# A change to a kernel

A Trainium2 kernel in raw Bass. Each change is traced through the code before it is run; then its result is given, and at the end why.

## The inputs

From the reference program:

~~~python
kernel_name = 'mk_metaformer_d1_conv_nchw384_r2_755444'
~~~

The reference program's inputs, by name, type and shape:

~~~text
x: float32 [16, 192, 32, 32]
L0_conv_weight: float32 [192, 1, 7, 7]
L0_ffn_W1: float32 [768, 192]
L0_ffn_b1: float32 [768]
L0_ffn_W2: float32 [192, 768]
L0_ffn_b2: float32 [192]
~~~

## The kernel

This version passes the check below.

~~~python
import concourse.bass as bass
from concourse import mybir
from contextlib import ExitStack
F32 = mybir.dt.float32
F16 = mybir.dt.float16
ALU = mybir.AluOpType
ACT = mybir.ActivationFunctionType
AX = mybir.AxisListType
RMAX = bass.bass_isa.ReduceOp.max
P = 128
B, C, H, W = 16, 192, 32, 32
PIX = H * W
HID = 4 * C
KS, PAD = 7, 3
GROUPS = 5
C1 = C - P
PAIRS = B // 2
CHUNKS = (2, 3, 3)
FIRST = (0, CHUNKS[0], CHUNKS[0] + CHUNKS[1])
QW = 32
HALF = PIX // 2
QTR = HALF // 2
HROWS = H // 2
TILES = B
JOBS = 2 * TILES
TW = 3 * HALF
NST = 3 * HROWS
DEV = 4
CUN = 4
UNITS = 32 // CUN
SLOT0 = (2 * CHUNKS[0] + 3, 2 * (CHUNKS[0] + CHUNKS[1]) + 3, TILES + 2 * CHUNKS[0])
SLOTF = TILES + 2 * (CHUNKS[0] + CHUNKS[1])
WITH = tuple(z - a for a, z in zip(SLOT0, SLOT0[1:] + (SLOTF,)))
PW = 3 * PIX
XSC, WSC = 16.0, 256.0
QB, QEPS = 128.0, 1e-5
CLIP = 127.99999237060547
HSC = 256.0
MT = HID // P
MH = MT // 2
RP1 = HID // GROUPS // 3
RP2 = C // GROUPS
FT = (B // GROUPS * GROUPS) * 2
GT = FT // GROUPS
LAST = FT - GT
OW = HALF + QTR
YR, Y2R = 8, 8
LAGA = GT
LAG2 = LAGA + 1
LAGE = LAG2 + 1
LAGF = LAGE + GT
LEAD = 2
RW = 64
PREP = 3 + 2 + MT
KP = 2 * KS
def build(nc, x, cw, w1, b1, w2, b2, out):
    ctx = ExitStack()
    with ctx:
        arena = ctx.enter_context(nc.sbuf_tensor("arena", [P, 51712], F32))
        def view(at, words, dt=F32):
            v = arena[:, at:at + words]
            return v if dt == F32 else v.bitcast(dt)
        def sb(name, shape, dt=F32):
            return ctx.enter_context(nc.sbuf_tensor(name, shape, dt))
        def sem(name):
            return ctx.enter_context(nc.semaphore(name))
        ker_d = nc.dram_tensor("ker_d", (C // 2, RW, 2 * KP), F16).ap()
        band_d = nc.dram_tensor("band_d", (C // 2, QW, QW * 2 * KP), F16).ap()
        wt_d = nc.dram_tensor("wt_d", (P, 2 * HID + MT * C), F16).ap()
        x1_d = nc.dram_tensor("x1_d", (B, C, PIX), F32).ap()
        tn_d = nc.dram_tensor("tn_d", (B, C, PIX), F32).ap()
        R0 = DEV * TW
        R1 = R0 + CHUNKS[0] * PW
        R3 = R1 + max(CHUNKS[:2]) * PW
        R2 = R3 + CHUNKS[2] * PW
        A2 = R2 + max(CHUNKS[1:]) * PW
        A3 = A2 + 2 * 2 * 2 * QW * 4 * KP // 2
        assert A3 + 3 * TW == 51712
        def split_pairs(at, pairs):
            return [view(at + e * pairs * PW // 2, pairs * PW // 2, F16)
                    .rearrange("p (k s h i) -> p k s h i", k=pairs, s=3, h=H) for e in range(2)]
        XC = [view(a, k * PW).rearrange("p (k s n) -> p k s n", k=k, s=3)
              for a, k in zip((R0, R1, R2), CHUNKS)]
        XN = [split_pairs(a, k) for a, k in zip((R1, R2, R3), CHUNKS)]
        BD = view(A2, A3 - A2, F16).rearrange("p (g r c j k) -> p g r c j k", g=2, r=2, c=P, j=2)
        STG = view(A3, 3 * TW).rearrange("p (r s n) -> p r s n", r=3, s=3)
        DV = view(0, DEV * TW).rearrange("p (r s n) -> p r s n", r=DEV, s=3)
        w1f = view(R3, GROUPS * 3 * C).rearrange("p (g n) -> p g n", g=GROUPS)
        at = R3 + GROUPS * 3 * C
        w1s = view(at, GROUPS * 3 * C // 2, F16).rearrange("p (g r c) -> p g r c", g=GROUPS, r=3)
        at += GROUPS * 3 * C // 2
        w2f = view(at, GROUPS * HID).rearrange("p (g n) -> p g n", g=GROUPS)
        at += GROUPS * HID
        w2s = view(at, GROUPS * HID // 2, F16).rearrange("p (g m f) -> p g m f", g=GROUPS, m=MT)
        at += GROUPS * HID // 2
        kraw = view(at, 98)[0:C // 2].rearrange("p (s a b) -> p s a b", s=2, a=KS)
        kacc = view(at + 98, 98)[0:C // 2].rearrange("p (s a b) -> p s a b", s=2, a=KS)
        kpad = view(at + 196, 896, F16)[0:C // 2].rearrange("p (t s k) -> p t s k", t=RW, s=2)
        ones = view(at + 1092, P)
        assert at + 1220 <= A2
        WTN = 2 * HID + MT * C
        at = A2
        def weights(v):
            return (v[:, 0:HID], v[:, HID:2 * HID], v[:, 2 * HID:WTN].rearrange("p (m c) -> p m c", m=MT))
        wtb = view(R3, WTN // 2, F16)
        W1P, W1Q, W2P = weights(wtb)
        TAW = view(at, 2 * HALF).rearrange("p (r n) -> p r n", r=2)
        TA = view(at, 2 * HALF, F16).rearrange("p (r n) -> p r n", r=2)
        at += 2 * HALF
        TB = view(at, 2 * (HALF + 1), F16).rearrange("p (r n) -> p r n", r=2)
        at += 2 * (HALF + 1) + 2
        HI = view(at, MT * HALF, F16).rearrange("p (r m n) -> p r m n", r=2, m=MT)
        at += MT * HALF
        WT = view(at, WTN // 2, F16)
        W1A, W1B, W2T = weights(WT)
        at += WTN // 2
        assert at <= A3
        Y = view(R0, YR * MT * HALF).rearrange("p (r m n) -> p r m n", r=YR, m=MT)
        assert R0 + YR * MT * HALF == R2
        Y2 = view(R2, Y2R * OW).rearrange("p (r n) -> p r n", r=Y2R)
        XO = view(R2 + Y2R * OW, 2 * OW).rearrange("p (r n) -> p r n", r=2)
        assert (Y2R + 2) * OW <= A2 - R2
        assert LAST % YR == 0 and GT == YR - 2 and GT * OW <= 2 * MT * HALF
        SPARE = view(R0 + GT * MT * HALF, GT * OW).rearrange("p (r n) -> p r n", r=GT)
        sumlo = sb("sumlo", [P, P])
        sumhi = sb("sumhi", [P, P])
        sumall = sb("sumall", [P, P])
        ident = sb("ident", [P, P], F16)
        b1s = sb("b1s", [P, MT])
        b2s = sb("b2s", [P, 2])
        eps = sb("eps", [P, 2])
        S1 = sb("S1", [P, 2, NST])
        S2 = sb("S2", [P, 2, NST])
        MU = sb("MU", [P, 2, NST])
        SD = sb("SD", [P, 2, NST])
        RS = sb("RS", [P, 2, NST])
        wsum = sb("wsum", [P, 2 * GROUPS])
        wmean = sb("wmean", [P, 2 * GROUPS])
        am = sb("am", [P, GT])
        am2 = sb("am2", [P, GT])
        gm = sb("gm", [P, 8])
        bank = [ctx.enter_context(nc.psum_tensor(f"bank{i}", [P, 512], F32)) for i in range(5)]
        sqp = ctx.enter_context(nc.psum_tensor("sqp", [P, TW], F32))
        cps = bank[0:4]
        stp = bank[4]
        m1p = bank[0:4]
        m2p = [[bank[4][:, :], sqp[:, 0:512]], [sqp[:, 512:1024], sqp[:, 1024:1536]]]
        t1a = bank[0][:, 0:480].bitcast(F16)
        t1b = bank[1][:, 0:480].bitcast(F16)
        t2 = [bank[2 + m // 3][:, (m % 3) * 96:(m % 3) * 96 + 95].bitcast(F16).rearrange("p (g q) -> p g q", g=GROUPS)
              for m in range(MT)]
        ld_w = sem("ld_w"); ld_k = sem("ld_k"); ld_b = sem("ld_b")
        ld_x = [sem(f"ld_x{i}") for i in range(3)]
        ld_band = [sem(f"ld_band{r}") for r in range(2)]
        st_ker = sem("st_ker"); st_band = sem("st_band"); st_wt = sem("st_wt"); ld_wt = sem("ld_wt")
        st_x1 = sem("st_x1"); st_tn = sem("st_tn")
        consts = sem("consts"); zeroed = sem("zeroed")
        ker_step = sem("ker_step"); bias_step = sem("bias_step")
        prep_sum = sem("prep_sum"); prep_tot = sem("prep_tot"); prep_mean = sem("prep_mean")
        prep_sign = sem("prep_sign"); prep_t = sem("prep_t"); prep_done = sem("prep_done")
        ln = {n: sem(f"ln_{n}") for n in "s1 mps mu d sq s2 vps sd r xn hi lo".split()}
        xb = sem("xb")
        xadd = sem("xadd")
        xt = sem("xt")
        tt = sem("tt")
        conv = sem("conv")
        free = [sem(f"free{i}") for i in range(4)]
        ld_ta = [sem(f"ld_ta{i}") for i in range(2)]
        ld_xo = [sem(f"ld_xo{i}") for i in range(2)]
        ld_xl = sem("ld_xl")
        st_o = [sem(f"st_o{i}") for i in range(2)]
        st_tail = sem("st_tail")
        mm1 = sem("mm1"); ev1 = sem("ev1"); mm2 = [sem("mm2a"), sem("mm2b")]; ev2 = sem("ev2")
        amx = sem("amx"); amx2 = sem("amx2")
        gmx = sem("gmx"); gall = sem("gall"); gsc_t = sem("gsc_t"); gsc = sem("gsc")
        gmx2 = sem("gmx2"); gall2 = sem("gall2"); gsc2_t = sem("gsc2_t"); gsc2 = sem("gsc2")
        gelu = sem("gelu"); hs = sem("hs"); hi2 = sem("hi2"); lo2 = sem("lo2"); lo2v = sem("lo2v")
        clipd = sem("clipd"); fin = sem("fin")
        block = ctx.enter_context(nc.Block())
        def xslab(t, dram):
            k, cols = t // 2, slice((t % 2) * HALF, (t % 2 + 1) * HALF)
            return (dram[2 * k:2 * k + 2, 0:P, cols].rearrange("b c n -> c b n"),
                    dram[2 * k, P:C, cols], dram[2 * k + 1, P:C, cols])
        def load_x(eng, t, slot):
            a, lo, hi = xslab(t, x)
            eng.dma_start(STG[:, slot, 0:2, :], a).then_inc(ld_x[slot], 16)
            eng.dma_start(STG[0:C1, slot, 2, :], lo).then_inc(ld_x[slot], 16)
            eng.dma_start(STG[C1:P, slot, 2, :], hi).then_inc(ld_x[slot], 16)
        def store_tile(eng, t, dst, slot, done):
            a, lo, hi = xslab(t, dst)
            eng.dma_start(a, STG[:, slot, 0:2, :]).then_inc(done, 16)
            eng.dma_start(lo, STG[0:C1, slot, 2, :]).then_inc(done, 16)
            eng.dma_start(hi, STG[C1:P, slot, 2, :]).then_inc(done, 16)
        def chunk_of(t):
            c = max(c for c in range(3) if t // 2 >= FIRST[c])
            return c, t // 2 - FIRST[c]
        def xtile(t):
            c, k = chunk_of(t)
            return XC[c][:, k, :, (t % 2) * HALF:(t % 2 + 1) * HALF]
        def dev(n):
            return DV[:, n % DEV]
        def source(n):
            return dev(n) if 2 * CHUNKS[0] <= n < TILES else xtile(n % TILES)
        def brings(n):
            return n >= TILES + 2 * CHUNKS[0]
        def brought(n):
            return n + 1 if n < TILES else n + 1 - 2 * CHUNKS[0]
        def slot_free(eng, n):
            if n >= DEV:
                eng.wait_ge(ln["lo"], n - DEV + 1)
        def slot(n, stages, channel=None, after=()):
            for i, (stage, lag) in enumerate(stages):
                if 0 <= n - lag < JOBS:
                    stage(n - lag)
                for j in range(CUN):
                    if channel and after[j] == i:
                        channel(j)
        def part(n, e):
            if n < TILES:
                (c, k), h0 = chunk_of(n), (n % 2) * HROWS
                return XN[c][e][:, k, :, h0:h0 + HROWS, :]
            return xtile(n - TILES).bitcast(F16).rearrange("p s (h i e) -> p s h i e", i=QW, e=2)[:, :, :, :, e]
        def rows(v):
            return v.rearrange("p s (h i) -> p s h i", i=QW)
        def per_row(v, par):
            return v[:, par, :].rearrange("p (s h) -> p s h", s=3).unsqueeze(3).to_broadcast([P, 3, HROWS, QW])
        def channel(v, i):
            return v[:, :, :, :, i:i + 1] if isinstance(i, int) else v[:, :, :, :, bass.ds(i, 1)]
        def conv_words(g, chunk, i):
            ns, pairs = 2 - g, CHUNKS[chunk]
            at = 2 * g * pairs * H
            v = XC[chunk][:, :, 2 * g:2 * g + ns, :].rearrange("p k s (h i) -> p k s h i", i=QW)
            return channel(v, i).rearrange("p k s h o -> p k (s h o)"), \
                cps[i % CUN][:, at:at + pairs * ns * H].rearrange("p (k n) -> p k n", k=pairs)
        def low_half(u):
            return Y[:, u % YR, :, :].bitcast(F16).rearrange("p m (n e) -> p m n e", e=2)[:, :, :, 0]
        def low_parts(u):
            if u < LAST:
                return (slice(0, MH), slice(MH, MT)), None
            return (slice(0, 2), slice(2, 4)), slice(4, MT)
        def result(u):
            if u < LAST:
                return XO[:, u % 2, :]
            return SPARE[:, u - LAST, :]
        def halves(dram, b, cols):
            return [dram[b, P:C, cols.start + e * QTR:cols.start + (e + 1) * QTR] for e in range(2)]
        def next_x(eng, n):
            if brings(n + 1) and n + 1 < JOBS:
                eng.wait_ge(xb, brought(n))
                load_x(eng, n + 1 - TILES, 2)
        def results(eng, n):
            if TILES <= n < JOBS:
                eng.wait_ge(xt, n - TILES + 1)
                store_tile(eng, n - TILES, x1_d, 0, st_x1)
            if TILES <= n - 4 < JOBS:
                eng.wait_ge(tt, n - TILES - 3)
                store_tile(eng, n - TILES - 4, tn_d, 1, st_tn)
        @block.sync
        def _(sp):
            sp.dma_start(kraw, cw.rearrange("(p s) o a b -> p (s o) a b", s=2)).then_inc(ld_k, 16)
            for t in range(3):
                load_x(sp, t, t)
            sp.wait_ge(ker_step, 12)
            sp.dma_start(ker_d, kpad.rearrange("p t s k -> p t (s k)")).then_inc(st_ker, 16)
            for g in range(GROUPS):
                sp.dma_start(w1f[0:RP1, g, :], w1[g * 3 * RP1:(g + 1) * 3 * RP1, :]
                             .rearrange("(p r) c -> p (r c)", r=3)).then_inc(ld_w, 16)
                sp.dma_start(w2f[0:RP2, g, :], w2[g * RP2:(g + 1) * RP2, :]).then_inc(ld_w, 16)
            sp.wait_ge(st_ker, 16)
            for n in range(4):
                m0, mn, step = n * (C // 8), C // 8, 2 * KP
                src = bass.AP(ker_d.tensor, (m0 * RW + QW - 1) * step, [[RW * step, mn], [-step, QW], [1, QW * step]])
                sp.dma_start(band_d[m0:m0 + mn, :, :], src).then_inc(st_band, 16)
            sp.dma_start(b1s[:, :], b1.rearrange("(m p) -> p m", p=P), allow_slow_non_contiguous=True).then_inc(ld_b, 16)
            sp.dma_start(b2s[:, 0:1], b2[0:P].rearrange("(p o) -> p o", o=1)).then_inc(ld_b, 16)
            for e in range(2):
                sp.dma_start(b2s[e * C1:(e + 1) * C1, 1:2], b2[P:C].rearrange("(p o) -> p o", o=1)).then_inc(ld_b, 16)
            for t in range(3, SLOT0[0] + 2):
                sp.wait_ge(xb, t - 2)
                load_x(sp, t, t % 3)
            sp.wait_ge(st_band, 64)
            sp.wait_ge(zeroed, 1)
            def load_bands(pair, r, done):
                if done is not None:
                    sp.wait_ge(conv, done)
                for q in range(4):
                    quads = band_d.rearrange("(q m) w n -> q m w n", q=C // QW)[q::4 + q % 2 - q]
                    at = slice(pair, pair + 1) if isinstance(pair, int) else bass.ds(pair, 1)
                    src = quads[0:2, at, :, :].rearrange("g o w n -> w (g o) n")
                    dst = BD[q * QW:(q + 1) * QW, :, r, q * QW:(q + 1) * QW, :, :].rearrange("p g c j k -> p g (c j k)")
                    sp.dma_start(dst, src).then_inc(ld_band[r], 16)
            for r in range(2):
                load_bands(r, r, None)
            for chunk in range(3):
                with sp.Fori(1 if chunk == 0 else 0, UNITS) as m:
                    for r in range(2):
                        load_bands(2 * m + r, r, 4 * m + 2 * r - 2 + 32 * chunk)
            def load_tokens(s):
                b, half, cols = s // 2, s % 2, slice((s % 2) * HALF, (s % 2 + 1) * HALF)
                sp.wait_ge(st_tn, 48 * (b // 2 * 2 + half + 1))
                if s >= 2:
                    sp.wait_ge(mm1, MT * (s - 1))
                sp.dma_start(TAW[:, s % 2, :], tn_d[b, 0:P, cols]).then_inc(ld_ta[s % 2], 16)
                src = tn_d[b, P:C, cols].bitcast(F16)
                sp.dma_start(TB[0:C1, s % 2, 1:1 + 2 * HALF], src).then_inc(ld_ta[s % 2], 16)
                sp.dma_start(TB[C1:P, s % 2, 0:2 * HALF], src).then_inc(ld_ta[s % 2], 16)
            def load_x1(u):
                b, half, cols = u // 2, u % 2, slice((u % 2) * HALF, (u % 2 + 1) * HALF)
                here = ld_xo[u % 2] if u < LAST else ld_xl
                sp.wait_ge(st_x1, 48 * (b // 2 * 2 + half + 1))
                if 2 <= u < LAST:
                    sp.wait_ge(st_o[u % 2], 48 * (u // 2))
                sp.dma_start(result(u)[:, 0:HALF], x1_d[b, 0:P, cols]).then_inc(here, 16)
                for e, src in enumerate(halves(x1_d, b, cols)):
                    sp.dma_start(result(u)[e * C1:(e + 1) * C1, HALF:OW], src).then_inc(here, 16)
            def store(u):
                b, cols = u // 2, slice((u % 2) * HALF, (u % 2 + 1) * HALF)
                sp.wait_ge(fin, u + 1)
                sp.dma_start(out[b, 0:P, cols], result(u)[:, 0:HALF]).then_inc(st_o[u % 2], 16)
                for e, dst in enumerate(halves(out, b, cols)):
                    sp.dma_start(dst, result(u)[e * C1:(e + 1) * C1, HALF:OW]).then_inc(st_o[u % 2], 16)
            sp.wait_ge(conv, 3 * QW)
            sp.wait_ge(st_wt, 16)
            sp.dma_start(WT, wt_d[:, :]).then_inc(ld_wt, 16)
            for s in range(-LEAD, FT + LAGF + 1):
                n = SLOTF + LEAD + s
                next_x(sp, n)
                results(sp, n)
                if 0 <= s + 2 < FT:
                    load_tokens(s + 2)
                if 0 <= s - LAGF - 1 < FT:
                    store(s - LAGF - 1)
                if s == LAST + LAG2 + 1:
                    sp.wait_ge(mm2[1], LAST)
                    for u in range(LAST, FT):
                        load_x1(u)
                if 0 <= s - LAGF + 1 < LAST:
                    if s - LAGF + 1 == 0:
                        sp.wait_ge(tt, TILES)
                    load_x1(s - LAGF + 1)
                if s == LAGF:
                    sp.wait_ge(st_x1, 48 * TILES)
                    sp.dma_start(out[B - 1, :, :], x1_d[B - 1, :, :]).then_inc(st_tail, 16)
            sp.wait_ge(st_tail, 16)
            for e in range(2):
                sp.wait_ge(st_o[e], 48 * (FT // 2))
            sp.wait_ge(st_tn, 48 * TILES)
        @block.gpsimd
        def _(pool):
            pool.memset(ident[:, :], 0.0).then_inc(consts, 1)
            pool.memset(sumlo[:, :], 0.0).then_inc(consts, 1)
            pool.memset(sumhi[:, :], 0.0).then_inc(consts, 1)
            pool.memset(sumall[:, :], 0.0).then_inc(consts, 1)
            pool.memset(ones, 1.0).then_inc(consts, 1)
            pool.memset(eps[:, 0:1], 1e-6 / (XSC * XSC)).then_inc(consts, 1)
            pool.memset(eps[:, 1:2], 1e-5 / (XSC * XSC)).then_inc(consts, 1)
            n = 7
            pool.wait_ge(consts, n)
            pool.affine_select(out=ident[:, :], in_=ident[:, :], compare_op=ALU.not_equal, fill=1.0, base=0,
                               pattern=[[-1, P]], channel_multiplier=1).then_inc(consts, 1)
            n += 1
            for q in range(4):
                for m in (sumall, sumlo if q < 2 else sumhi):
                    v = m[:, :].rearrange("p (a b) -> p a b", b=QW)
                    pool.affine_select(out=v, in_=v, compare_op=ALU.not_equal, fill=1.0, base=-q * QW,
                                       pattern=[[0, 4], [-1, QW]], channel_multiplier=1).then_inc(consts, 1)
                    n += 1
                    pool.wait_ge(consts, n)
            pool.memset(view(A2, A3 - A2), 0.0).then_inc(zeroed, 1)
            def centre(n):
                pool.wait_ge(ln["mu"], n + 1)
                slot_free(pool, n)
                pool.tensor_tensor(out=rows(dev(n)), in0=rows(source(n)), in1=per_row(MU, n % 2),
                                   op=ALU.subtract).then_inc(ln["d"], 1)
            def scale(n):
                pool.wait_ge(ln["r"], n + 1)
                v = rows(dev(n))
                pool.tensor_tensor(out=v, in0=v, in1=per_row(RS, n % 2), op=ALU.mult).then_inc(ln["xn"], 1)
            def low(n):
                if n >= TILES:
                    pool.wait_ge(ln["hi"], n + 1)
                    pool.tensor_tensor(out=part(n, 1), in0=rows(dev(n)), in1=part(n, 0),
                                       op=ALU.subtract).then_inc(ln["lo"], 1)
            stages = ((low, 3), (scale, 2), (centre, 0))
            for n in range(SLOTF):
                slot(n, stages)
            for s in range(-LEAD, FT + LAGF):
                slot(SLOTF + LEAD + s, stages)
                if 1 <= s <= FT and s % GT == 0:
                    g = s // GT - 1
                    pool.wait_ge(gmx, g + 1)
                    pool.partition_all_reduce(gm[:, 1:2], gm[:, 0:1], P, RMAX).then_inc(gall, 1)
                u = s - LAGA
                if 0 <= u < FT:
                    for e, ms in enumerate(low_parts(u)[0]):
                        pool.wait_ge(hi2, 2 * u + 1 + (ms.stop > MH))
                        pool.tensor_tensor(out=low_half(u)[:, ms, :], in0=Y[:, u % YR, ms, :],
                                           in1=HI[:, u % 2, ms, :], op=ALU.subtract).then_inc(lo2, 1)
                u = s - LAGE
                if 0 <= u < FT and u % GT == GT - 1:
                    pool.wait_ge(gmx2, u // GT + 1)
                    pool.partition_all_reduce(gm[:, 5:6], gm[:, 4:5], P, RMAX).then_inc(gall2, 1)
        @block.scalar
        def _(act):
            def stat(dst, src, func, bias=None, **kw):
                def go(o, i, lo, hi):
                    b = {} if bias is None else {"bias": bias[lo:hi, :]}
                    return act.activation(o, i, func, **b, **kw)
                go(dst[:, 0:2 * HROWS], src[:, 0:2 * HROWS], 0, P)
                go(dst[0:C1, 2 * HROWS:NST], src[0:C1, 0:HROWS], 0, C1)
                return go(dst[C1:P, 2 * HROWS:NST], src[C1:P, HROWS:2 * HROWS], C1, P)
            def mean(n):
                act.wait_ge(ln["mps"], n + 1)
                stat(MU[:, n % 2, :], stp[:, (n % 2) * 32:(n % 2) * 32 + 32], ACT.Copy, scale=1.0 / C) \
                    .then_inc(ln["mu"], 1)
            def deviation(n):
                act.wait_ge(ln["vps"], n + 1)
                p = n // TILES
                stat(SD[:, n % 2, :], stp[:, 64 + (n % 2) * 32:96 + (n % 2) * 32], ACT.Sqrt,
                     bias=eps[:, p:p + 1], scale=1.0 / (C * XSC * XSC)).then_inc(ln["sd"], 1)
            def square(n):
                act.wait_ge(ln["d"], n + 1)
                if n >= 1:
                    act.wait_ge(ln["s2"], n)
                act.activation(sqp[:, :].rearrange("p (s n) -> p s n", s=3), dev(n), ACT.Square) \
                    .then_inc(ln["sq"], 1)
            def high(n):
                act.wait_ge(ln["xn"], n + 1)
                if n == 2 * CHUNKS[0]:
                    act.wait_ge(prep_done, PREP)
                if n == 2 * (CHUNKS[0] + CHUNKS[1]):
                    act.wait_ge(st_wt, 16)
                if n >= TILES:
                    act.wait_ge(xt, n - TILES + 1)
                act.activation(part(n, 0), rows(dev(n)), ACT.Copy).then_inc(ln["hi"], 1)
            stages = ((deviation, 2), (high, 3), (square, 1), (mean, 0))
            def signs(g):
                act.activation(w1s[0:RP1, g, :, :], w1f[0:RP1, g, :].rearrange("p (r c) -> p r c", r=3), ACT.Sign,
                               bias=wmean[0:RP1, g:g + 1], scale=1.0).then_inc(prep_sign, 1)
                act.activation(w2s[0:RP2, g, :, :], w2f[0:RP2, g, :].rearrange("p (m f) -> p m f", m=MT), ACT.Sign,
                               bias=wmean[0:RP2, GROUPS + g:GROUPS + g + 1], scale=1.0).then_inc(prep_sign, 1)
            for n in range(SLOT0[0]):
                slot(n, stages)
                if n == 3:
                    act.wait_ge(prep_mean, 2)
                if 3 <= n < 6:
                    for g in range(2 * n - 6, min(2 * n - 4, GROUPS)):
                        signs(g)
            act.wait_ge(prep_done, PREP)
            act.dma_start(wt_d[:, :], wtb).then_inc(st_wt, 16)
            def fetch(n):
                if n + 2 < TILES:
                    act.wait_ge(xb, n)
                    load_x(act, n + 2, (n + 2) % 3)
                next_x(act, n)
            def keep(n):
                results(act, n)
            def evac(chunk, i):
                act.wait_ge(conv, QW * chunk + i + 1)
                for g in range(2):
                    dst, src = conv_words(g, chunk, i)
                    act.activation(dst, src, ACT.Copy, scale=1.0 / (XSC * WSC)).then_inc(free[i % CUN], 1)
            stages = ((deviation, 2), (high, 3), (square, 1), (fetch, 0), (mean, 0), (keep, 0))
            for n in range(SLOT0[0], SLOT0[1]):
                slot(n, stages)
            for chunk in (1, 2):
                for m in range(UNITS):
                    if m < WITH[chunk]:
                        slot(SLOT0[chunk] + m, stages, lambda j: evac(chunk, CUN * m + j), (0, 2, 4, 5))
                    else:
                        for j in range(CUN):
                            evac(chunk, CUN * m + j)
            def hidden(s):
                for m in range(MT):
                    c = s * MT + m
                    act.wait_ge(mm1, c + 1)
                    if m == 0 and s == 0:
                        act.wait_ge(tt, 2 * CHUNKS[0])
                    if m == 0 and s == CHUNKS[0]:
                        act.wait_ge(tt, SLOTF - TILES)
                    if m == 0 and s >= YR:
                        act.wait_ge(mm2[1], s - YR + 1)
                    act.activation(Y[:, s % YR, m, :], m1p[c % 4][:, :], ACT.Identity, bias=b1s[:, m:m + 1],
                                   scale=1.0).then_inc(ev1, 1)
            def gelus(u):
                act.wait_ge(gsc, u // GT + 1)
                act.activation(Y[:, u % YR, :, :], Y[:, u % YR, :, :], ACT.Gelu, scale=gm[:, 3:4]).then_inc(gelu, 1)
            def highs(u):
                for e in range(2):
                    ms = slice(e * MH, (e + 1) * MH)
                    act.wait_ge(hs, 2 * u + e + 1)
                    if u >= 2:
                        act.wait_ge(mm2[1], u - 1)
                    act.activation(HI[:, u % 2, ms, :], Y[:, u % YR, ms, :], ACT.Copy).then_inc(hi2, 1)
            stages = ((deviation, 2), (high, 3), (square, 1), (mean, 0))
            for s in range(-LEAD, FT + LAGF):
                slot(SLOTF + LEAD + s, stages)
                u = s - LAGA
                if 0 <= s < FT and (u < 0 or u % GT == 0):
                    hidden(s)
                if 0 <= u < FT - GT or u == FT - GT:
                    gelus(u)
                if 0 <= s < FT and not (u < 0 or u % GT == 0):
                    hidden(s)
                if FT - GT <= u < FT - 1:
                    gelus(u + 1)
                if 0 <= u < FT:
                    highs(u)
        @block.vector
        def _(dve):
            v = nc.vector
            v.memset(kpad, 0.0).then_inc(ker_step, 1)
            dve.wait_ge(ld_k, 16)
            rev = slice(None, None, -1)
            def rot(s, k):
                w = kraw[:, s, :, :]
                if k == 1:
                    return w[:, :, rev].rearrange("p a b -> p b a")
                if k == 2:
                    return w[:, rev, rev]
                return w[:, rev, :].rearrange("p a b -> p b a")
            n = 1
            for k in (1, 2, 3):
                for s in range(2):
                    v.tensor_tensor(out=kacc[:, s, :, :], in0=(kraw if k == 1 else kacc)[:, s, :, :], in1=rot(s, k),
                                    op=ALU.add).then_inc(ker_step, 1)
                n += 2
                dve.wait_ge(ker_step, n)
            v.tensor_scalar(kacc, kacc, 0.25 * WSC, None, ALU.mult).then_inc(ker_step, 1)
            dve.wait_ge(ker_step, 8)
            kr = kpad.rearrange("p t s (a e) -> p s t a e", e=2)
            t0 = QW - PAD - 1
            ends = [(kacc[:, s, :, :].rearrange("p a b -> p b a")[:, rev, :],
                     kr[:, s, t0:t0 + KS, :, 0], kr[:, s, t0:t0 + KS, :, 1]) for s in range(2)]
            for src, high, low in ends:
                v.tensor_copy(high, src).then_inc(ker_step, 1)
            dve.wait_ge(ker_step, 10)
            for src, high, low in ends:
                v.tensor_tensor(out=low, in0=src, in1=high, op=ALU.subtract).then_inc(ker_step, 1)
            def weight_sums():
                dve.wait_ge(ld_w, 160)
                v.memset(wsum[:, :], 0.0).then_inc(bias_step, 1)
                dve.wait_ge(bias_step, 1)
                v.reduce_sum(wsum[0:RP1, 0:GROUPS], w1f[0:RP1, :, :], axis=AX.X).then_inc(prep_sum, 1)
                v.reduce_sum(wsum[0:RP2, GROUPS:], w2f[0:RP2, :, :], axis=AX.X).then_inc(prep_sum, 1)
            def weight_means():
                dve.wait_ge(prep_tot, 1)
                v.tensor_scalar(wmean[:, 0:GROUPS], bank[0][:, 0:GROUPS], -1.0 / (3 * RP1 * C), None, ALU.mult) \
                    .then_inc(prep_mean, 1)
                v.tensor_scalar(wmean[:, GROUPS:], bank[0][:, GROUPS:2 * GROUPS], -1.0 / (RP2 * HID), None, ALU.mult) \
                    .then_inc(prep_mean, 1)
                dve.wait_ge(ld_b, 64)
                v.tensor_scalar(b1s[:, :], b1s[:, :], XSC, None, ALU.mult).then_inc(bias_step, 1)
                v.tensor_scalar(b2s[:, :], b2s[:, :], HSC, None, ALU.mult).then_inc(bias_step, 1)
                dve.wait_ge(bias_step, 3)
            def weight_copies():
                dve.wait_ge(prep_t, 1)
                v.memset(W1P[:, GROUPS * 3 * RP1:], 0.0).then_inc(prep_done, 1)
                v.memset(W1Q[:, GROUPS * 3 * RP1:], 0.0).then_inc(prep_done, 1)
                v.memset(W2P[:, :, GROUPS * RP2:], 0.0).then_inc(prep_done, 1)
                for dst, src in ((W1P, t1a), (W1Q, t1b)):
                    o = dst[:, 0:GROUPS * 3 * RP1].rearrange("p (g q r) -> p g r q", g=GROUPS, r=3)
                    i = src.rearrange("p (g r q) -> p g r q", g=GROUPS, r=3)[:, :, :, 0:RP1]
                    v.tensor_copy(o, i).then_inc(prep_done, 1)
                dve.wait_ge(prep_t, 2)
                for m in range(MT):
                    v.tensor_copy(W2P[:, m, 0:GROUPS * RP2].rearrange("p (g q) -> p g q", g=GROUPS),
                                  t2[m]).then_inc(prep_done, 1)
            def bring(n):
                if n < TILES:
                    dve.wait_ge(ld_x[n % 3], 48 * (n // 3 + 1))
                    if n >= 2 * CHUNKS[0]:
                        slot_free(dve, n)
                    v.transpose(source(n), STG[:, n % 3, :, :]).then_inc(xb, 1)
                    dve.wait_ge(xb, n + 1)
                elif brings(n):
                    added = n - TILES - 2 * CHUNKS[0] + 1
                    dve.wait_ge(ld_x[2], 48 * (TILES // 3 + added))
                    slot_free(dve, n)
                    v.transpose(dev(n), STG[:, 2, :, :]).then_inc(xb, 1)
                    dve.wait_ge(xb, brought(n))
                    if n in SLOT0 or n == SLOTF:
                        for f in free:
                            dve.wait_ge(f, 2 * UNITS * (chunk_of(n - TILES)[0] + 1))
                    x1 = xtile(n - TILES)
                    v.tensor_tensor(out=x1, in0=x1, in1=dev(n), op=ALU.add).then_inc(xadd, 1)
                    dve.wait_ge(xadd, added)
            def red1(n):
                if n == TILES:
                    for f in free:
                        dve.wait_ge(f, 2 * UNITS)
                v.reduce_sum(S1[:, n % 2, :].rearrange("p (s h) -> p s h", s=3), rows(source(n)), axis=AX.X) \
                    .then_inc(ln["s1"], 1)
                if n >= TILES:
                    if n > TILES:
                        dve.wait_ge(st_x1, 48 * (n - TILES))
                    v.transpose(STG[:, 0, :, :], xtile(n - TILES)).then_inc(xt, 1)
            def red2(n):
                dve.wait_ge(ln["sq"], n + 1)
                v.reduce_sum(S2[:, n % 2, :], sqp[:, :].rearrange("p (a i) -> p a i", i=QW), axis=AX.X) \
                    .then_inc(ln["s2"], 1)
            def recip(n):
                dve.wait_ge(ln["sd"], n + 1)
                v.reciprocal(RS[:, n % 2, :], SD[:, n % 2, :]).then_inc(ln["r"], 1)
            def low(n):
                if n < TILES:
                    dve.wait_ge(ln["hi"], n + 1)
                    v.tensor_tensor(out=part(n, 1), in0=rows(dev(n)), in1=part(n, 0),
                                    op=ALU.subtract).then_inc(ln["lo"], 1)
            def back(n):
                if n >= TILES:
                    dve.wait_ge(ln["lo"], n + 1)
                    if n > TILES:
                        dve.wait_ge(st_tn, 48 * (n - TILES))
                    v.transpose(STG[:, 1, :, :], xtile(n - TILES)).then_inc(tt, 1)
            stages = ((bring, 0), (red1, 0), (back, 4), (low, 3), (recip, 2), (red2, 1))
            def add_conv(i):
                dve.wait_ge(conv, i + 1)
                for g in range(2):
                    xs, ps = conv_words(g, 0, i)
                    v.scalar_tensor_tensor(out=xs, in0=ps, scalar=1.0 / (XSC * WSC), in1=xs, op0=ALU.mult,
                                           op1=ALU.add).then_inc(free[i % CUN], 1)
            for n in range(SLOT0[0]):
                slot(n, stages)
                if n == 1:
                    weight_sums()
                if n == 2:
                    weight_means()
            weight_copies()
            for m in range(UNITS):
                if m < WITH[0]:
                    slot(SLOT0[0] + m, stages, lambda j: add_conv(CUN * m + j), (0, 1, 3, 4))
                else:
                    for j in range(CUN):
                        add_conv(CUN * m + j)
            for n in range(SLOT0[1], SLOTF):
                slot(n, stages)
            def vector_low(u):
                ms = low_parts(u)[1]
                dve.wait_ge(hi2, 2 * u + 2)
                v.tensor_tensor(out=low_half(u)[:, ms, :], in0=Y[:, u % YR, ms, :], in1=HI[:, u % 2, ms, :],
                                op=ALU.subtract).then_inc(lo2v, 1)
            for s in range(-LEAD, FT + LAGF):
                slot(SLOTF + LEAD + s, stages)
                if 1 <= s <= FT:
                    u = s - 1
                    dve.wait_ge(ev1, MT * (u + 1))
                    v.tensor_reduce(am[:, u % GT:u % GT + 1], Y[:, u % YR, :, :], AX.XY, ALU.max,
                                    apply_absolute_value=True).then_inc(amx, 1)
                    if u % GT == GT - 1:
                        g = u // GT + 1
                        dve.wait_ge(amx, s)
                        v.tensor_reduce(gm[:, 0:1], am[:, :], AX.X, ALU.max).then_inc(gmx, 1)
                        dve.wait_ge(gall, g)
                        v.tensor_scalar(gm[:, 2:3], gm[:, 1:2], 1.0 / XSC, QEPS, ALU.mult, ALU.add).then_inc(gsc_t, 1)
                        dve.wait_ge(gsc_t, 2 * g - 1)
                        v.reciprocal(gm[:, 2:3], gm[:, 2:3]).then_inc(gsc_t, 1)
                        dve.wait_ge(gsc_t, 2 * g)
                        if g >= 2:
                            dve.wait_ge(gelu, GT * (g - 1))
                        v.tensor_scalar(gm[:, 3:4], gm[:, 2:3], QB / XSC, None, ALU.mult).then_inc(gsc, 1)
                u = s - LAGA
                if 0 <= u < FT:
                    for e in range(2):
                        ms = slice(e * MH, (e + 1) * MH)
                        dve.wait_ge(gelu, u + 1)
                        v.tensor_scalar(Y[:, u % YR, ms, :], Y[:, u % YR, ms, :], HSC, HSC * CLIP, ALU.mult, ALU.min) \
                            .then_inc(hs, 1)
                u = s - LAGF
                if 0 <= u < FT and u % GT == 0:
                    g = u // GT + 1
                    dve.wait_ge(gall2, g)
                    v.tensor_scalar(gm[:, 6:7], gm[:, 5:6], 1.0 / HSC, QEPS, ALU.mult, ALU.add) \
                        .then_inc(gsc2_t, 1)
                    dve.wait_ge(gsc2_t, 2 * g - 1)
                    v.reciprocal(gm[:, 6:7], gm[:, 6:7]).then_inc(gsc2_t, 1)
                    dve.wait_ge(gsc2_t, 2 * g)
                    v.tensor_scalar(gm[:, 7:8], gm[:, 6:7], QB / HSC, None, ALU.mult).then_inc(gsc2, 1)
                if 0 <= u < FT:
                    dve.wait_ge(gsc2, u // GT + 1)
                    v.tensor_scalar(Y2[:, u % Y2R, :], Y2[:, u % Y2R, :], gm[:, 7:8], CLIP, ALU.mult, ALU.min) \
                        .then_inc(clipd, 1)
                    if u < LAST:
                        dve.wait_ge(ld_xo[u % 2], 48 * (u // 2 + 1))
                    else:
                        dve.wait_ge(ld_xl, 48 * GT)
                    dve.wait_ge(clipd, u + 1)
                    v.scalar_tensor_tensor(out=result(u), in0=Y2[:, u % Y2R, :], scalar=-CLIP,
                                           in1=result(u), op0=ALU.max, op1=ALU.add).then_inc(fin, 1)
                u = s - LAGE
                if 0 <= u < FT:
                    if u == 0:
                        dve.wait_ge(tt, TILES)
                    if u >= Y2R:
                        dve.wait_ge(fin, u - Y2R + 1)
                    for e, cols in ((0, slice(0, HALF)), (1, slice(HALF, OW))):
                        dve.wait_ge(mm2[e], u + 1)
                        v.tensor_scalar(Y2[:, u % Y2R, cols], m2p[e][u % 2][:, 0:cols.stop - cols.start],
                                        b2s[:, e:e + 1], None, ALU.add).then_inc(ev2, 1)
                    dve.wait_ge(ev2, 2 * (u + 1))
                    v.tensor_reduce(am2[:, u % GT:u % GT + 1], Y2[:, u % Y2R, :], AX.X, ALU.max,
                                    apply_absolute_value=True).then_inc(amx2, 1)
                    if u % GT == GT - 1:
                        dve.wait_ge(amx2, u + 1)
                        v.tensor_reduce(gm[:, 4:5], am2[:, :], AX.X, ALU.max).then_inc(gmx2, 1)
                if LAST <= s - LAGA < FT:
                    vector_low(s - LAGA)
        @block.tensor
        def _(pe):
            t = nc.tensor
            def channel_sums(out0, s):
                for img, edge in ((0, sumlo), (1, sumhi)):
                    o = stp[:, out0 + img * HROWS:out0 + (img + 1) * HROWS]
                    t.matmul(o, sumall[:, :], s[:, img * HROWS:(img + 1) * HROWS], start=True, stop=False)
                    last = t.matmul(o, edge[:, :], s[:, 2 * HROWS:NST], start=False, stop=True)
                return last
            def sums1(n, par):
                pe.wait_ge(ln["s1"], n + 1)
                channel_sums(par * 32, S1[:, par, :]).then_inc(ln["mps"], 1)
            def sums2(n, par):
                pe.wait_ge(ln["s2"], n + 1)
                channel_sums(64 + par * 32, S2[:, par, :]).then_inc(ln["vps"], 1)
            def stage2(n):
                if n + 1 < JOBS:
                    pe.wait_ge(ln["mu"], n + 2)
                else:
                    pe.wait_ge(ln["sd"], n)
                sums2(n, n % 2)
            def stage1(n):
                if n >= 2:
                    pe.wait_ge(ln["sd"], n - 1)
                elif n == 1:
                    pe.wait_ge(ln["mu"], 1)
                sums1(n, n % 2)
            stages = ((stage2, 2), (stage1, 0))
            def conv_channel(chunk, m, j4, first):
                j, r, i, pairs = j4 % 2, j4 // 2, CUN * m + j4, CHUNKS[chunk]
                if not first:
                    pe.wait_ge(free[j4], 2 * m + 2 * UNITS * chunk)
                pe.wait_ge(ld_band[r], 64 * m + 64 * (UNITS * chunk + 1))
                for g in range(2):
                    ns, at = 2 - g, 2 * g * pairs * H
                    ps = cps[j4][:, at:at + pairs * ns * H].rearrange("p (k s h) -> p k s h", k=pairs, s=ns)
                    order = [PAD] + [a for a in range(KS) if a != PAD]
                    for kh in order:
                        dh = kh - PAD
                        lo, hi = max(0, -dh), min(H, H - dh)
                        for wpart, xpart in ((0, 0), (0, 1), (1, 0)):
                            mv = channel(XN[chunk][xpart][:, :, 2 * g:2 * g + ns, lo + dh:hi + dh, :], i)
                            last = t.matmul(ps[:, :, :, lo:hi], BD[:, g, r, :, j, 2 * kh + wpart],
                                            mv.rearrange("p k s h o -> p k s (h o)"),
                                            start=(kh == PAD and wpart == xpart == 0),
                                            stop=(kh == order[-1] and wpart == 1))
                last.then_inc(conv, 1)
            def unit(chunk, m, parity=None, first=False):
                for j4 in range(CUN):
                    conv_channel(chunk, m, j4, first)
                    if parity is None:
                        continue
                    if j4 == 0:
                        pe.wait_ge(ln["mu"], m + SLOT0[chunk])
                        sums2(m + (SLOT0[chunk] - 2), parity)
                    if j4 == 1:
                        pe.wait_ge(ln["sd"], m + (SLOT0[chunk] - 1))
                        sums1(m + SLOT0[chunk], parity)
            pe.wait_ge(consts, 16)
            for n in range(SLOT0[0]):
                slot(n, stages)
                if n == 2:
                    pe.wait_ge(prep_sum, 2)
                    t.matmul(bank[0][:, 0:2 * GROUPS], ones, wsum[:, :], start=True, stop=True).then_inc(prep_tot, 1)
            pe.wait_ge(prep_sign, 2 * GROUPS)
            for g in range(GROUPS):
                for r in range(3):
                    c = (3 * g + r) * 64
                    t.transpose(t1a[:, c:c + RP1], w1s[0:RP1, g, r, 0:P], ident[0:RP1, 0:RP1])
                    t.transpose(t1b[:, c:c + RP1], w1s[0:RP1, g, r, C1:C], ident[0:RP1, 0:RP1])
                    last = t.transpose(t1b[0:C1, c:c + RP1], w1s[0:RP1, g, r, P:C], ident[0:RP1, 0:RP1])
            last.then_inc(prep_t, 1)
            for m in range(MT):
                for g in range(GROUPS):
                    last = t.transpose(t2[m][:, g, :], w2s[0:RP2, g, m, :], ident[0:RP2, 0:RP2])
            last.then_inc(prep_t, 1)
            pe.wait_ge(prep_done, PREP)
            for chunk in range(3):
                pe.wait_ge(ln["lo"], 2 * (FIRST[chunk] + CHUNKS[chunk]))
                par, have, m0 = SLOT0[chunk] % 2, WITH[chunk], 0
                if chunk == 0:
                    unit(0, 0, par, first=True)
                    m0 = 1
                with pe.Fori(m0, m0 + (have - m0) // 2) as h:
                    for e in range(2):
                        unit(chunk, 2 * h + (e - m0), (par + m0 + e) % 2)
                if (have - m0) % 2:
                    unit(chunk, have - 1, (par + have - 1) % 2)
                with pe.Fori(have, UNITS) as m:
                    unit(chunk, m)
            for f in free:
                pe.wait_ge(f, 3 * 2 * UNITS)
            for s in range(-LEAD, FT + LAG2):
                slot(SLOTF + LEAD + s, stages)
                if s == 0:
                    pe.wait_ge(ld_wt, 16)
                if 0 <= s < FT:
                    pe.wait_ge(ld_ta[s % 2], 48 * (s // 2 + 1))
                    ta = TA[:, s % 2, :].rearrange("p (n e) -> p n e", e=2)
                    tb = TB[:, s % 2, 1:1 + 2 * HALF].rearrange("p (n e) -> p n e", e=2)
                    for m in range(MT):
                        c = s * MT + m
                        if c >= 4:
                            pe.wait_ge(ev1, c - 3)
                        o = m1p[c % 4][:, :]
                        fs = slice(m * P, (m + 1) * P)
                        t.matmul(o, W1A[:, fs], ta[:, :, 0], start=True, stop=False)
                        t.matmul(o, W1A[:, fs], ta[:, :, 1], start=False, stop=False)
                        t.matmul(o, W1B[:, fs], tb[:, :, 0], start=False, stop=True).then_inc(mm1, 1)
                u = s - LAG2
                if 0 <= u < FT:
                    if u == 0:
                        pe.wait_ge(ln["sd"], JOBS)
                    if u >= 2:
                        pe.wait_ge(ev2, 2 * (u - 1))
                    ours, vectors = low_parts(u)
                    for m in range(MT):
                        for e, ms in enumerate(ours):
                            if m == ms.start:
                                pe.wait_ge(lo2, 2 * u + e + 1)
                        if vectors and m == vectors.start:
                            pe.wait_ge(lo2v, u - LAST + 1)
                        for n, src in enumerate((HI[:, u % 2, m, :], low_half(u)[:, m, :])):
                            last = t.matmul(m2p[0][u % 2], W2T[:, m, 0:P], src, start=(m == n == 0),
                                            stop=(m == MT - 1 and n == 1))
                    last.then_inc(mm2[0], 1)
                    for m in range(MT):
                        for n, src in enumerate((HI[:, u % 2, m, :], low_half(u)[:, m, :])):
                            for e in range(2):
                                last = t.matmul(m2p[1][u % 2][e * C1:(e + 1) * C1, 0:QTR], W2T[:, m, P:C],
                                                src[:, e * QTR:(e + 1) * QTR], start=(m == n == 0),
                                                stop=(m == MT - 1 and n == 1))
                    last.then_inc(mm2[1], 1)
def kernel(x, L0_conv_weight, L0_ffn_W1, L0_ffn_b1, L0_ffn_W2, L0_ffn_b2):
    import numpy as np
    import concourse.bacc as bacc
    from concourse.bass_utils import run_bass_kernel_spmd
    nc = bacc.Bacc("TRN2", target_bir_lowering=False, num_devices=1)
    arrays, args = {}, []
    for name, a in (("x", np.asarray(x).reshape(B, C, PIX)), ("cw", L0_conv_weight), ("w1", L0_ffn_W1),
                    ("b1", L0_ffn_b1), ("w2", L0_ffn_W2), ("b2", L0_ffn_b2)):
        a = np.ascontiguousarray(a)
        arrays[name] = a
        args.append(nc.dram_tensor(name, a.shape, mybir.dt.from_np(a.dtype), kind="ExternalInput").ap())
    out = nc.dram_tensor("out", (B, C, PIX), F32, kind="ExternalOutput").ap()
    build(nc, *args, out)
    r = run_bass_kernel_spmd(nc, [arrays], core_ids=[0])
    return r.results[0]["out"].reshape(B, C, H, W)
~~~

## The check

Each version is built for the chip and then run in the instruction-level simulator with its race detector on. The run must end, and the outputs must be finite and agree with the reference within bounds. A version can fail by a data race, a semaphore race, a deadlock, NaN or inf, wrong values, a read of memory that it has not written, or a refusal by the build. The simulator fills memory that was never written with NaN and refuses most reads of bytes that still belong to an earlier tile.

## Change 1, to the kernel above

~~~diff
--- before.py
+++ after.py
@@ -205,6 +205,8 @@
             return n >= TILES + 2 * CHUNKS[0]
         def brought(n):
             return n + 1 if n < TILES else n + 1 - 2 * CHUNKS[0]
+        def added(n):
+            return n - TILES - 2 * CHUNKS[0] + 1
         def slot_free(eng, n):
             if n >= DEV:
                 eng.wait_ge(ln["lo"], n - DEV + 1)
@@ -245,9 +247,9 @@
         def halves(dram, b, cols):
             return [dram[b, P:C, cols.start + e * QTR:cols.start + (e + 1) * QTR] for e in range(2)]
         def next_x(eng, n):
-            if brings(n + 1) and n + 1 < JOBS:
-                eng.wait_ge(xb, brought(n))
-                load_x(eng, n + 1 - TILES, 2)
+            if brings(n + 2) and n + 2 < JOBS:
+                eng.wait_ge(xb, brought(n + 1))
+                load_x(eng, n + 2 - TILES, 2)
         def results(eng, n):
             if TILES <= n < JOBS:
                 eng.wait_ge(xt, n - TILES + 1)
@@ -275,7 +277,7 @@
             sp.dma_start(b2s[:, 0:1], b2[0:P].rearrange("(p o) -> p o", o=1)).then_inc(ld_b, 16)
             for e in range(2):
                 sp.dma_start(b2s[e * C1:(e + 1) * C1, 1:2], b2[P:C].rearrange("(p o) -> p o", o=1)).then_inc(ld_b, 16)
-            for t in range(3, SLOT0[0] + 2):
+            for t in range(3, SLOT0[0] + 3):
                 sp.wait_ge(xb, t - 2)
                 load_x(sp, t, t % 3)
             sp.wait_ge(st_band, 64)
@@ -381,7 +383,15 @@
                     pool.wait_ge(ln["hi"], n + 1)
                     pool.tensor_tensor(out=part(n, 1), in0=rows(dev(n)), in1=part(n, 0),
                                        op=ALU.subtract).then_inc(ln["lo"], 1)
-            stages = ((low, 3), (scale, 2), (centre, 0))
+            def add(n):
+                if brings(n):
+                    pool.wait_ge(xb, brought(n))
+                    if n in SLOT0 or n == SLOTF:
+                        for f in free:
+                            pool.wait_ge(f, 2 * UNITS * (chunk_of(n - TILES)[0] + 1))
+                    x1 = xtile(n - TILES)
+                    pool.tensor_tensor(out=x1, in0=x1, in1=dev(n), op=ALU.add).then_inc(xadd, 1)
+            stages = ((low, 3), (centre, 0), (scale, 2), (add, -1))
             for n in range(SLOTF):
                 slot(n, stages)
             for s in range(-LEAD, FT + LAGF):
@@ -449,9 +459,9 @@
             act.wait_ge(prep_done, PREP)
             act.dma_start(wt_d[:, :], wtb).then_inc(st_wt, 16)
             def fetch(n):
-                if n + 2 < TILES:
-                    act.wait_ge(xb, n)
-                    load_x(act, n + 2, (n + 2) % 3)
+                if n + 3 < TILES:
+                    act.wait_ge(xb, n + 1)
+                    load_x(act, n + 3, n % 3)
                 next_x(act, n)
             def keep(n):
                 results(act, n)
@@ -572,21 +582,16 @@
                     if n >= 2 * CHUNKS[0]:
                         slot_free(dve, n)
                     v.transpose(source(n), STG[:, n % 3, :, :]).then_inc(xb, 1)
+                elif brings(n):
+                    dve.wait_ge(ld_x[2], 48 * (TILES // 3 + added(n)))
+                    slot_free(dve, n)
+                    v.transpose(dev(n), STG[:, 2, :, :]).then_inc(xb, 1)
+            def red1(n):
+                if n < TILES:
                     dve.wait_ge(xb, n + 1)
                 elif brings(n):
-                    added = n - TILES - 2 * CHUNKS[0] + 1
-                    dve.wait_ge(ld_x[2], 48 * (TILES // 3 + added))
-                    slot_free(dve, n)
-                    v.transpose(dev(n), STG[:, 2, :, :]).then_inc(xb, 1)
-                    dve.wait_ge(xb, brought(n))
-                    if n in SLOT0 or n == SLOTF:
-                        for f in free:
-                            dve.wait_ge(f, 2 * UNITS * (chunk_of(n - TILES)[0] + 1))
-                    x1 = xtile(n - TILES)
-                    v.tensor_tensor(out=x1, in0=x1, in1=dev(n), op=ALU.add).then_inc(xadd, 1)
-                    dve.wait_ge(xadd, added)
-            def red1(n):
-                if n == TILES:
+                    dve.wait_ge(xadd, added(n))
+                elif n == TILES:
                     for f in free:
                         dve.wait_ge(f, 2 * UNITS)
                 v.reduce_sum(S1[:, n % 2, :].rearrange("p (s h) -> p s h", s=3), rows(source(n)), axis=AX.X) \
@@ -613,13 +618,14 @@
                     if n > TILES:
                         dve.wait_ge(st_tn, 48 * (n - TILES))
                     v.transpose(STG[:, 1, :, :], xtile(n - TILES)).then_inc(tt, 1)
-            stages = ((bring, 0), (red1, 0), (back, 4), (low, 3), (recip, 2), (red2, 1))
+            stages = ((red1, 0), (back, 4), (low, 3), (bring, -1), (recip, 2), (red2, 1))
             def add_conv(i):
                 dve.wait_ge(conv, i + 1)
                 for g in range(2):
                     xs, ps = conv_words(g, 0, i)
                     v.scalar_tensor_tensor(out=xs, in0=ps, scalar=1.0 / (XSC * WSC), in1=xs, op0=ALU.mult,
                                            op1=ALU.add).then_inc(free[i % CUN], 1)
+            bring(0)
             for n in range(SLOT0[0]):
                 slot(n, stages)
                 if n == 1:
@@ -627,12 +633,17 @@
                 if n == 2:
                     weight_means()
             weight_copies()
+            def add_lagging(c):
+                if 0 <= c - 2:
+                    add_conv(c - 2)
             for m in range(UNITS):
                 if m < WITH[0]:
-                    slot(SLOT0[0] + m, stages, lambda j: add_conv(CUN * m + j), (0, 1, 3, 4))
+                    slot(SLOT0[0] + m, stages, lambda j: add_lagging(CUN * m + j), (0, 2, 3, 4))
                 else:
                     for j in range(CUN):
-                        add_conv(CUN * m + j)
+                        add_lagging(CUN * m + j)
+            for i in range(QW - 2, QW):
+                add_conv(i)
             for n in range(SLOT0[1], SLOTF):
                 slot(n, stages)
             def vector_low(u):
~~~

### Trace

1. Hunks in order.
- New helper `added(n)`.
- `next_x` runs one job earlier: `brings(n + 2)`, waits `xb` for job n+1, loads STG slot 2.
- SP preloads tiles 3..9 instead of 3..8.
- Pool gains `add` at lag -1 (reads `xb`, `free`; writes XC; increments `xadd`), and its order becomes low, centre, scale, add.
- `fetch` loads tile n+3 after `xb` n+1.
- DVE `bring` loses the add and its own waits; `red1` takes the `xb`/`xadd` waits.
- DVE order becomes red1, back, low, bring(-1), recip, red2, with `bring(0)` ahead.
- `add_conv` runs two channels late, with `after` (0,2,3,4) and a tail of 30 and 31.

2. Constants: SLOT0=(7,13,20), SLOTF=26, WITH=(6,7,6), JOBS=32. `brings` holds from n=20. `slot` guards `0 <= n - lag < JOBS`, so lag -1 covers jobs 1..31; `bring(0)` covers job 0. Pool never needs `add(0)`.

3. Do the staging loads overwrite unread data? SP: t=3 waits `xb`>=1, which is bring(0), the last reader of slot 0. t=9 waits `xb`>=7, which is bring(6), also slot 0. ACT's first `fetch` is at 7: tile 10, slot 1, `xb`>=8, bring(7) done. Its last is n=12: tile 15, `xb`>=13. Tiles 3..15 are each loaded once, and tile n+1 is issued by slot n-2, ahead of bring(n+1) in DVE slot n.

4. Second pass: the first `next_x` load is at n=18, tile 4 into slot 2, waiting `brought(19)`=16, so bring(14) has read slot 2. Tiles 2,5,8,11,14 gave `ld_x[2]`=240; bring(20) waits 48*(5+1)=288. At n=19 the wait is `brought(20)`=17. ACT covers n through 25 (job 27), SP takes n=26..29 (jobs 28..31). `n + 2 < JOBS` stops there, and the counts agree.

5. Does bring(n+1) overwrite live `dev`? It reuses the buffer of job n-3; `slot_free` asks `lo`>=n-2, i.e. low(n-3). For jobs below 16 DVE issues `low` just before `bring`: slot 3 has low(0), then bring(4). For job 20 low(16) is Pool's first stage of slot 19; it needs high(16), ACT's slot 19 stage before `fetch`, which needs scale(16) from Pool slot 18. No circle there.

6. Can ACT `next_x(n)` block the chain? It waits on bring(n+1) in DVE slot n. That needs red1(n), back(n-4), `lo` n-2, and a load issued in ACT slot n-1. red1(n) needs `st_x1` from results(n-1), and back(n-4) needs `st_tn` from results(n-1); both belong to the previous slot. mean(n), which follows on ACT, is wanted by none of them. Cleared.

7. Centre now precedes scale on Pool. centre(n) needs mean(n), hence sums1(n), whose wait is `sd`>=n-1, deviation(n-2). ACT before mean(n) needs `xn`>=n-2, scale(n-3) of Pool slot n-1, not scale(n-2). At slot 2, deviation(0), square(1) and mean(2) all run without scale(0). Reordering closes no cycle.

8. The moved add. Pool slot 19 ends with add(20): `xb`>=17, then `free`>=16*2=32 on all four. Chunk 1's last evacuations, channels 28..31, follow ACT slot 19 and depend on PE unit 7, which asks nothing of Pool slot 20. scale(17) has already been issued. add(26) in Pool slot 25 waits 48, fed by units 6 and 7 after slot 25. The test `n in SLOT0 or n == SLOTF` names 20 and 26. Both inputs are SBUF F32 [P,3,512], so Pool touches no PSUM.

9. Are the add's results ordered with readers? red1(20) waits `xadd`>=1. centre(20) writes the `dev` that add read, but waits `mu`, which follows red1 and so `xadd`. For ordinary jobs red1 waits `xb`>=n+1, and Pool's centre inherits it through `s1`, `mps` and `mu`. Job 16 still takes the `free`>=16 wait, since `brings(16)` is false; 17..19 follow on DVE.

10. Lagged convolution. In slot 7+m DVE does channels 4m-2 after red1, 4m-1 after low, 4m after bring, 4m+1 after recip. PE channel 4m+2 waits `free[2]`>=2m, satisfied by 4m-2; sums1(n), issued before it, wants only red1(n). Channel 4m+3 needs 4m-1, after low(n-3), whose high needs deviation(n-2) and so sums2(n-2), issued right after channel 4m. Channels 4m and 4m+1 need ones finished in trip m-1. First trip: 0 and 1 only. Slot 12 handles 18..21; the two later units handle 22..29, and the tail does 30, 31. Each `free` reaches 16. Chunk 1 waits exactly 16 before reusing a bank, so ACT's increments cannot stand in for missing DVE ones.

11. Small double buffers. S1: red1(n) follows red2(n-2), whose `sq` chain proves sums1(n-2). S2: recip(n-2) waits `sd`, proving sums2(n-3), before red2(n-1). RS: recip(n-2) follows low/back of job n-4, hence scale(n-4). MU: square(n-2) in ACT slot n-1 proves centre(n-2) before mean(n).

12. `lo` has two incrementers: DVE through job 15, Pool from 16. Could Pool's overtake? low(16) needs `hi`, scale(16) and recip(16), which DVE issues after low(15) in slot 18. ScalarE/VectorE queues are strict FIFO according to the Trainium skill's PSUM page, so recip(16) does not overtake low(15), and the `r` increment is made at its completion.

13. Tail: SP at n=28 loads job 30, then `load_tokens(2)` waits `mm1`>=6 from PE s=0. PE slot 28 needs add(28), from Pool slot 27, whose load was at n=26. ACT hidden(0) needs `tt`>=4, already passed in slot 23. hidden(2) needs `tt`>=10, back(25) at slot 29, covering every add into XC[1] before Y overwrites it. SP s=1 then loads job 31, used by bring(31) at slot 30.

14. Weighing: no fault emerged. The riskiest new access is Pool's in-place add into XC while ACT evacuates; it is closed by `pool.wait_ge(f, 2 * UNITS * (chunk_of(n - TILES)[0] + 1))` before and `dve.wait_ge(xadd, added(n))` after. The forecast is a pass, with leftover risk in the long slot cycle.

Verdict before the run: it passes the check (chance of passing: 88 in 100).

### Result

The version passed the check.

## Why change 1 passed

A near version deadlocked:

~~~text
DeadlockException: Deadlock detected!
simulate(): machine quiescent with 31 timeline(s) still parked — deadlock:
  core 0 I-100: parked on SemWait { wait: SyncWait { sync_type: semaphore, id: 136, ant_name: Some("xb"), wait_mode: sem_ge_imm, wait_value: Some(5), wait_reg: None }, receive_overhead_ns: 0 }
  core 0 I-1245: parked on SemWait { wait: SyncWait { sync_type: semaphore, id: 130, ant_name: Some("ln_vps"), wait_mode: sem_ge_imm, wait_value: Some(3), wait_reg: None }, receive_overhead_ns: 8 }
[cut]
~~~

From that version to this one:

~~~diff
--- before.py
+++ after.py
@@ -619,5 +619,5 @@
                         dve.wait_ge(st_tn, 48 * (n - TILES))
                     v.transpose(STG[:, 1, :, :], xtile(n - TILES)).then_inc(tt, 1)
-            stages = ((red1, 0), (bring, -1), (back, 4), (low, 3), (recip, 2), (red2, 1))
+            stages = ((red1, 0), (back, 4), (low, 3), (bring, -1), (recip, 2), (red2, 1))
             def add_conv(i):
                 dve.wait_ge(conv, i + 1)
@@ -639,5 +639,5 @@
             for m in range(UNITS):
                 if m < WITH[0]:
-                    slot(SLOT0[0] + m, stages, lambda j: add_lagging(CUN * m + j), (0, 1, 3, 4))
+                    slot(SLOT0[0] + m, stages, lambda j: add_lagging(CUN * m + j), (0, 2, 3, 4))
                 else:
                     for j in range(CUN):
~~~

The most fragile place is DVE's early `bring(n+1)`. From job 4 it calls `slot_free(dve, n)`, so `bring(4)` waits for `ln["lo"]` at 4 - 4 + 1 = 1. For jobs below 16 that increment comes from DVE's own `low`, and `low(0)` runs in slot 3, the same slot as `bring(4)`. In `stages = ((red1, 0), (back, 4), (low, 3), (bring, -1), (recip, 2), (red2, 1))` the increment is issued first.

The near version put `(bring, -1)` ahead of `(low, 3)`. DVE then waits in slot 3 for `lo` >= 1 with `low(0)` behind that wait on its own queue. `xb` stays at 4, which fits the parked wait for `xb` 5: likely SP's load of tile 7, with `sp.wait_ge(xb, t - 2)`. `red2(2)` also stands behind `bring(4)`, so PE never gets past the first wait of `sums2(2)`, `ln["s2"]` >= 3, and `deviation(2)` waits for `ln_vps` 3, as printed.

The deciding rule comes from the code: a wait whose only increment stands later on the same in-order queue never ends. The changed `after` tuple only places the convolution channels among the reordered stages. In the kernel before the change `bring` had lag 0, so `bring(4)` ran in slot 4, after `low(0)` of slot 3.

On a chip. No chip run of this version is shown, and a pass in the simulator leaves that open.

The trace in hindsight. The forecast was right. Step 5 decided it: it set `slot_free` against `low` and recorded "slot 3 has low(0), then bring(4)", exactly the order the near version lacks. Step 10 is false where it says sums1(n) "wants only red1(n)": `unit` first runs `pe.wait_ge(ln["sd"], m + (SLOT0[chunk] - 1))`, a count of n - 1 and so deviation(n-2). That depends on sums2(n-2), issued after channel 4m of the same unit, so the conclusion stands. Step 14 ranks Pool's add as the riskiest access, while the near run broke at the order step 5 had closed. The pass settles the doubt over the long slot cycle for the simulator.

To carry over. When a pipeline stage is moved one job earlier on an in-order queue, compute the value its buffer-free wait needs at the first job that waits, and check that the same engine's own increment of that semaphore is issued before it in that slot.
